# A change to a kernel

A Trainium2 kernel in raw Bass. Each change is traced through the code before it is run; then its result is given, and at the end why.

## The inputs

From the reference program:

~~~python
kernel_name = 'mk_flamingo_gated_d4_seqx_r8_41e615'
~~~

The reference program's inputs, by name, type and shape:

~~~text
x: float32 [4, 256, 256]
ctx_1024: float32 [4, 256, 128]
fside_BxSx2_0: float32 [4, 256, 2]
fside_BxS2xS2_0: float32 [4, 256, 256]
g_xattn: float32 [4]
g_ffn: float32 [4]
L0_xattn_in_proj_w: float32 [256, 128]
L0_xattn_conv_w: float32 [256, 4]
L0_xattn_conv_b: float32 [256]
L0_xattn_x_proj_w: float32 [40, 256]
L0_xattn_dt_proj_w: float32 [256, 8]
L0_xattn_dt_proj_b: float32 [256]
L0_xattn_A_log: float32 [256, 16]
L0_xattn_D: float32 [256]
L0_ffn_A: float32 [8, 64, 256]
L0_ffn_B: float32 [8, 256, 64]
L0_ffn_Wr: float32 [8, 256]
L0_ffn_br: float32 [8]
L1_xattn_Wq: float32 [256, 2048]
L1_xattn_Wk: float32 [128, 2048]
L1_xattn_Wv: float32 [128, 2048]
L1_xattn_Wo: float32 [2048, 256]
L1_xattn_gq: float32 [128]
L1_xattn_gk: float32 [128]
L1_ffn_w_gate: float32 [1024, 256]
L1_ffn_w_up: float32 [1024, 256]
L1_ffn_w_down: float32 [256, 1024]
L2_xattn_Wq: float32 [256, 256]
L2_xattn_Wkv: float32 [128, 512]
L2_xattn_Wout: float32 [256, 256]
L2_xattn_bout: float32 [256]
L2_ffn_gate_w: float32 [8, 256]
L2_ffn_w_up: float32 [8, 1024, 256]
L2_ffn_w_down: float32 [8, 256, 512]
L3_ffn_gate_w: float32 [256, 768]
L3_ffn_up_w: float32 [256, 768]
L3_ffn_down_w: float32 [768, 256]
L3_ffn_gate_scale: float32 [768]
L3_ffn_up_scale: float32 [768]
L3_ffn_down_scale: float32 [256]
~~~

## The kernel

This version passes the check below. Parts that the changes do not touch are left out, as marked.

~~~python
from contextlib import ExitStack
import numpy as np
import concourse.bass as bass
from concourse import mybir
ALU = mybir.AluOpType
ACT = mybir.ActivationFunctionType
AX = mybir.AxisListType
F32 = mybir.dt.float32
BF16 = mybir.dt.bfloat16
F16 = mybir.dt.float16
P = 128
NB, SEQ, DM = 4, 256, 256
NT = NB * SEQ // P
NTOK = NB * SEQ
DC = DM // P
CTX = 128
HALF = 512
# ... lines 18 to 25 left out
def await_count(engine, semaphore, value):
    if isinstance(value, int) and value <= 0:
        return
    engine.wait_ge(semaphore, value)
class Core:
    def __init__(self, nc, ctx, dram):
        self.nc, self.dram = nc, dram
        sb = lambda name, shape, dt=F32: ctx.enter_context(nc.sbuf_tensor(name, shape, dt))
        self.X = sb("X", [P, NT, DM])
        self.xn = sb("xn", [P, NT, DM])
        self.xnT = sb("xnT", [P, DC, NTOK])
# ... lines 37 to 39 left out
        self.ident = sb("ident", [P, P])
        self.identh = sb("identh", [P, P], BF16)
        self.ones = sb("ones", [P, P])
        self.eps = sb("eps", [P, 1])
# ... lines 44 to 52 stand in the diff
        self.wback = sb("wback", [P, 3])
    def hold_keys(self, ctx):
        sb = lambda name, shape, dt=F32: ctx.enter_context(self.nc.sbuf_tensor(name, shape, dt))
        self.keys, self.wvo = sb("keys", [P, 16, NTOK]), sb("wvo", [P, 16, DM])
        self.wk_half, self.ctxT_half = sb("wk_half", [P, 2, 16, P], F16), sb("ctxT_half", [P, 2, NTOK], F16)
# ... lines 58 to 65 left out
        sb = lambda name, shape, dt=F32: ctx.enter_context(self.nc.sbuf_tensor(name, shape, dt))
        self.wup, self.wdn = sb("wup", [P, 8, DC * 2 * HALF]), sb("wdn", [P, 8, HALF // P * DM])
    def hold_rounded(self, ctx):
        sb = lambda name, shape, dt=F32: ctx.enter_context(self.nc.sbuf_tensor(name, shape, dt))
        self.rounded_w = [sb(f"rounded_w{i}", [P, DC * FP_FF], dt) for i, dt in enumerate((F16, F16, BF16))]
        self.gs, self.us, self.ds = sb("gs", [P, FP_FF // P]), sb("us", [P, FP_FF // P]), sb("ds", [P, DM])
# ... lines 72 to 79 left out
class Stage:
    def __init__(self, core, name):
        self.core, self.nc, self.name = core, core.nc, name
# ... lines 83 to 95 left out
    def sb(self, name, shape, dt=F32):
        return self.stack.enter_context(self.nc.sbuf_tensor(f"{self.name}_{name}", shape, dt))
# ... lines 98 to 107 stand in the diff
                dve.wait_ge(self.stats_done, t + 1)
                dve.bn_aggr(c.meanvar[:, t, :], c.stats[:, t, :]).then_inc(self.aggr_done, 1)
        for h, tiles in enumerate(halves):
            cols = slice(tiles[0], tiles[-1] + 1)
            dve.wait_ge(self.root_done, h + 1)
            dve.reciprocal(c.rstd[:, cols], c.rstd[:, cols]).then_inc(self.rstd_done, 1)
            dve.wait_ge(self.rstd_done, h + 1)
            for t in tiles:
                dve.tensor_scalar(c.xn[:, t, :], c.X[:, t, :], c.meanvar[:, t, 0:1], c.rstd[:, t:t + 1],
                                  ALU.subtract, ALU.mult).then_inc(self.xn_ready, 1)
# ... lines 118 to 133 left out
    def norm_bring(self, act):
        c = self.core
        for h in range(2):
            act.wait_ge(self.turned, 4 * (h + 1))
            for k in range(DC):
                act.copy(c.xnT[:, k, h * HALF:(h + 1) * HALF], c.bank[:, 2 * k + h, :]).then_inc(self.xnT_ready, 1)
# ... lines 140 to 151 left out
def stage_ssm(core):
# ... lines 153 to 156 left out
    XR = 2 * NS + DR
# ... lines 158 to 160 left out
    with core.stage("ssm") as s:
# ... lines 162 to 174 left out
        x_rows = s.sb("x_rows", [XR, NTOK])
        rest = s.sb("rest", [2 * NS, NTOK])
        mid = s.sb("mid", [2 * NS, NTOK], BF16)
        parts = s.sb("parts", [96, NTOK], BF16)
        b_row = s.sb("b_row", [P, NROW, NTOK])
        drive = s.sb("drive", [P, 2, NTOK])
        state = s.sb("state", [P, 2, NTOK])
        seen = s.sb("seen", [P, 2, NTOK])
        small, is_small = s.sb("small", [P, CC, NTOK]), s.sb("is_small", [P, CC, NTOK], mybir.dt.uint8)
# ... lines 184 to 190 stand in the diff
                 "parts_ready", "du_ready", "c_done", "decay_ready", "drive_ready", "scanned",
                 "seen_ready", "summed", "silu_z_done", "y_ready", "y_turned", "added")
        S = {n: s.sem(n) for n in names}
        b_in = [s.sem(f"b_in{r}") for r in range(NROW)]
        bank = core.bank
# ... lines 196 to 198 left out
        with nc.Block() as block:
            @block.sync
            def _(sp):
                sp.dma_start(w_in[:, :], d["l0x_in"]).then_inc(S["w_s"], 16)
                sp.dma_start(ctxT[:, :], d["ctxT"]).then_inc(S["w_s"], 16)
                sp.dma_start(chan[:, :, :], d["l0x_chan"].rearrange("(c p) k -> p c k", p=P)).then_inc(S["w_s"], 16)
                sp.dma_start(w_dt2[2 * NS:XR, :], d["l0x_dt2"]).then_inc(S["w_s"], 16)
                for j, g in enumerate(("g_xattn", "g_ffn")):
                    sp.dma_start(raw_gates[:, 4 * j:4 * j + 4], d[g].partition_broadcast(P)).then_inc(S["gates_s"], 16)
                sp.dma_start(core.ident[:, :], d["ident"]).then_inc(S["x_s"], 16)
# ... lines 209 to 217 stand in the diff
                for n in range(NS):
# ... lines 219 to 222 left out
            def _(pe):
                pe.wait_ge(S["w_s"], 4 * 16)
# ... lines 225 to 247 left out
                pe.wait_ge(S["s_s"], 2 * 16)
# ... lines 249 to 264 left out
                pe.wait_ge(S["x_s"], 2 * 16)
# ... lines 266 to 271 left out
                for t in range(NT):
                    b, h = t // 2, t % 2
                    if t % 4 == 0:
                        pe.wait_ge(S["y_ready"], 3 + t // 4)
# ... lines 276 to 282 left out
            def _(act):
# ... lines 284 to 293 left out
                act.wait_ge(S["set_up"], 2)
                s.norm_root(act)
                act.wait_ge(S["rows_done"], 1)
                act.copy(two(x_rows[:, :]), bank[0:XR, 4:6, :]).then_inc(S["rows_ready"], 1)
                act.wait_ge(S["rows_ready"], 1)
                act.copy(parts[0:2 * NS, :], x_rows[0:2 * NS, :]).then_inc(S["parts_hi"], 1)
                act.wait_ge(S["w_s"], 4 * 16)
# ... lines 301 to 328 left out
                act.activation(silu_z[:, :, :], core.xn[:, :, :], ACT.Silu).then_inc(S["silu_z_done"], 1)
                act.wait_ge(S["gates_s"], 2 * 16)
                act.activation(core.gates[:, :], raw_gates[:, :], ACT.Tanh).then_inc(S["silu_z_done"], 1)
# ... lines 332 to 338 stand in the diff
                    pool.tensor_scalar(skip_diag[:, k, :], core.ident[:, :], skip[:, k, :], None, ALU.mult
# ... lines 340 to 357 left out
            def _(dve):
                steps = [0]
                def chain(ins):
                    steps[0] += 1
                    ins.then_inc(S["step"], 1)
                    dve.wait_ge(S["step"], steps[0])
                dve.memset(core.ones[:, :], 1.0).then_inc(S["set_up"], 1)
                dve.memset(core.eps[:, :], LN_EPS).then_inc(S["set_up"], 1)
                dve.wait_ge(S["w_s"], 4 * 16)
# ... lines 367 to 377 left out
                dve.wait_ge(S["x_s"], 2 * 16)
# ... lines 379 to 424 left out
                for k in range(CC):
                    dve.wait_ge(S["summed"], STEPS - CC + k + 1)
                    z = silu_z[:, :, :].rearrange("p (b c) n -> p c b n", c=CC)[:, k, :, :]
                    for h in range(2):
                        dve.tensor_tensor(batches(seen[:, k, h * HALF:(h + 1) * HALF]), batches(bank[:, 4 + 2 * k + h, :]),
                                          z[:, 2 * h:2 * h + 2, :], ALU.mult).then_inc(S["y_ready"], 1)
# ... lines 431 to 440 left out
def stage_lora_moe(core):
    nc, d = core.nc, core.dram
    NE, RANK = 8, 64
    ER = NE * RANK
    JC = ER // P
# ... lines 446 to 463 left out
        core.vo_in = s.sem("vo_in")
# ... lines 465 to 469 left out
        bank = core.bank
# ... lines 471 to 596 left out
                def chain(ins):
                    links[0] += 1
                    ins.then_inc(chained, 1)
                    dve.wait_ge(chained, links[0])
# ... lines 601 to 665 left out
def stage_attention_16(core):
    nc, d = core.nc, core.dram
    NH, HD = 16, 128
# ... lines 669 to 672 left out
    with core.stage("a16") as s:
# ... lines 674 to 701 left out
        S = {n: s.sem(n) for n in names}
        bank = core.bank
        gate = core.gates[:, 1:2]
        RING, PAIRS = 3, NH // 2
# ... lines 706 to 715 left out
        with nc.Block() as block:
# ... lines 717 to 730 left out
            def _(pe):
# ... lines 732 to 763 left out
                def spread_of(g):
                    pe.wait_ge(S["k_rows"], g + 1)
                    await_count(pe, S["key_ready"], 4 * g)
                    for j in range(4):
                        rows = slice(32 * j, 32 * (j + 1))
# ... lines 769 to 845 left out
                def mix(n, m, j):
# ... lines 847 to 849 left out
                    halves = (p_hi, p_lo)
# ... lines 851 to 869 left out
                def keep_busy(n):
                    for _ in range(n):
                        pe.matmul(bank[:, 0, :], wk[:, 0, 0, :], ctxT[:, 0, 0:HALF], start=True, stop=True)
# ... lines 873 to 1266 left out
def stage_bitnet(core):
    nc, d = core.nc, core.dram
    FF = 1024
# ... lines 1270 to 1273 left out
    with core.stage("bit") as s:
# ... lines 1275 to 1282 left out
        silu, up = s.sb("silu", [P, 2, HALF]), s.sb("up", [P, 2, HALF])
# ... lines 1284 to 1294 left out
        gate_up, silu_done, inter_ready, inter_turned, interT_ready = (s.sem(n) for n in (
            "gate_up", "silu_done", "inter_ready", "inter_turned", "interT_ready"))
        negated = s.sem("negated")
        up_done, h_copied = s.sem("up_done"), s.sem("h_copied")
        h_done, h_read, fq_ready, fq_turned, fqT_ready, out_done, added = (s.sem(n) for n in (
            "h_done", "h_read", "fq_ready", "fq_turned", "fqT_ready", "out_done", "added"))
        bank = core.bank
# ... lines 1302 to 1304 left out
        with nc.Block() as block:
# ... lines 1306 to 1310 left out
            def _(pe):
# ... lines 1312 to 1354 left out
                def down(t):
                    pe.wait_ge(fqT_ready, t + 1)
                    await_count(pe, added, t)
                    for j in range(FC):
                        last = pe.matmul(bank[:, 6, 0:DM], fqT[:, t % 2, j, :], w_down[:, j, :],
                                         start=j == 0, stop=j == FC - 1)
                    last.then_inc(out_done, 1)
# ... lines 1362 to 1447 left out
            def _(dve):
                steps = [0]
                def chain(ins):
                    steps[0] += 1
                    ins.then_inc(step, 1)
                    dve.wait_ge(step, steps[0])
                halves = [range(h * NT // 2, (h + 1) * NT // 2) for h in range(2)]
# ... lines 1455 to 1490 left out
                def butterflies(t):
                    dve.wait_ge(h_done, 2 * t + 2)
                    f0, f1 = fly[:, 0, :], fly[:, 1, :]
                    pair = lambda a, m: a.rearrange("p (a two b) -> p a two b", two=2, b=m * P)
# ... lines 1495 to 1521 left out
def stage_attention_32(core):
    nc, d = core.nc, core.dram
    NH, HD = 32, 8
# ... lines 1525 to 1534 left out
    VW = HD + 1
    QUAD = 4
    ROWS = P // QUAD
# ... lines 1538 to 1542 left out
    with core.stage("a32") as s:
# ... lines 1544 to 1560 left out
        values = s.sb("values", [P, NT, NH, VW])
# ... lines 1562 to 1570 left out
        S = {n: s.sem(n) for n in names}
        placed = [s.sem(f"placed{k}") for k in range(NSH)]
        bank = core.bank
# ... lines 1574 to 1581 left out
        with nc.Block() as block:
# ... lines 1583 to 1602 left out
            def _(pe):
# ... lines 1604 to 1632 left out
                def keep_busy(n, into):
                    for _ in range(n):
                        pe.matmul(bank[:, into, :], k_stack[:, 0, 0:P], k_stack[:, 0, 0:HALF], start=True, stop=True)
# ... lines 1636 to 1651 left out
                def products(f, i, into):
                    b, u = f // NQ, f % NQ
                    rows = slice(ROWS * i, ROWS * (i + 1))
# ... lines 1655 to 1675 left out
                def scores(f, p):
# ... lines 1677 to 1683 left out
                    for kt in range(2):
                        for j in range(2):
                            rows = slice(ROWS * (2 * p + j), ROWS * (2 * p + j + 1))
# ... lines 1687 to 1770 left out
            def _(act):
# ... lines 1772 to 1812 left out
                def exps(f, p):
# ... lines 1814 to 1816 left out
                    at = score_banks(f, p)
# ... lines 1818 to 1843 left out
            def _(pool):
# ... lines 1845 to 1848 left out
                pool.memset(values[:, :, :, HD:VW], 1.0).then_inc(S["values_one"], 1)
                def low(t):
                    pool.wait_ge(S["hi_ready"], t + 1)
                    for k in range(2):
                        src = roped[:, t % 2, k * DM:(k + 1) * DM].rearrange("p (h d) -> p h d", d=HD)
                        at = 2 if k else 1
# ... lines 1855 to 1874 left out
            def _(dve):
                steps = [0]
                def chain(ins):
                    steps[0] += 1
                    ins.then_inc(S["step"], 1)
                    dve.wait_ge(S["step"], steps[0])
# ... lines 1881 to 1918 left out
                at = lambda a, e: a.rearrange("p (h n two) -> p h n two", two=2, n=HD // 2)[:, :, :, e]
# ... lines 1920 to 1938 left out
                def top_pair(f, p):
# ... lines 1940 to 1943 left out
                    first, at = QUAD * (f % 2) + 2 * p, find_banks(f, p)
                    dve.tensor_reduce(tops[:, f // 2 % 3, :, first:first + 2].rearrange("p q h -> p h q"),
                                      bank[:, at:at + 2, :].rearrange("p h (q n) -> p h q n", q=2),
                                      AX.X, ALU.max).then_inc(S["top_done"], 1)
# ... lines 1948 to 1982 left out
def stage_moe(core):
    nc, d = core.nc, core.dram
    NE, FF = 8, 512
    JC = FF // P
    NTILE = (2 * NTOK + NE * (P - 1)) // P
    NSLOT = NTILE * P
    XBUF, YBUF = 4, 3
    PAIRS, TAGS = 2 * NT, 5
    FP_STEP = 5
    FP_CHUNKS = (DC, DC, FP_FF // P)
    with core.stage("moe") as s:
# ... lines 1994 to 2000 left out
        before, ones_h = s.sb("before", [P, P], BF16), s.sb("ones_h", [P, P], BF16)
        tiles, ends, bases = (s.sb(n, [P, NE]) for n in ("tiles", "ends", "bases"))
        ones8 = s.sb("ones8", [P, NE])
# ... lines 2004 to 2021 stand in the diff
        w_turn, ctx_turn = s.sb("w_turn", [P, DC, NTOK]), s.sb("ctx_turn", [P, NTOK])
        fp_low, fp_high = (s.sb(n, [P, DC * FP_FF], mybir.dt.float8e4) for n in ("fp_low", "fp_high"))
        fp_large = s.sb("fp_large", [P, DC * FP_FF], mybir.dt.uint8)
        fp_doubled = s.sb("fp_doubled", [P, DC * FP_FF], F16)
# ... lines 2026 to 2047 stand in the diff
            @block.sync
            def _(sp):
# ... lines 2050 to 2055 left out
                def load_fp(i):
                    if i >= 1:
                        sp.wait_ge(low_done, i)
                        sp.wait_ge(sized, i)
                        sp.wait_ge(halved, i)
# ... lines 2061 to 2078 stand in the diff
                pe.wait_ge(loaded, 2 * 16)
                pe.wait_ge(s.xnT_ready, 4)
                for c in range(DC):
                    for j in range(4):
                        last = pe.matmul(bank[32 * j:32 * (j + 1), 7, 0:SEQ], wR[:, c, :], core.xnT[:, c, j * SEQ:(j + 1) * SEQ],
# ... lines 2084 to 2107 left out
                last.then_inc(listed, 1)
                def turn_x(i):
                    pe.wait_ge(x_in[i % XBUF], 16 * (i // XBUF + 1))
                    if i >= 1:
                        pe.wait_ge(xT_ready, i)
                    for c in range(DC):
                        last = pe.transpose(bank[:, 5, c * P:(c + 1) * P], xs[:, i % XBUF, c * P:(c + 1) * P],
                                            core.ident[:, :])
                    last.then_inc(x_turned, 1)
                def up(i):
                    e = pe.value_load(owner[0:1, i:i + 1], min_val=0, max_val=NE - 1)
                    experts.append(e)
                    pe.wait_ge(xT_ready, i + 1)
# ... lines 2121 to 2143 stand in the diff
                        last = pe.matmul(bank[:, 6 + i % 2, 0:DM], aT[:, i % 2, j, :],
# ... lines 2145 to 2150 stand in the diff
                pe.wait_ge(weights_in, 2 * (NE - EARLY) * 16)
                up(0)
                turn_x(1)
                for i in range(NTILE):
                    if i + 1 < NTILE:
# ... lines 2156 to 2171 stand in the diff
                act.wait_ge(shifted, 1)
                act.activation(e8[:, :, :], lg[:, :, :], ACT.Exp).then_inc(exps, 1)
                def bring_x(i):
                    act.wait_ge(x_turned, i + 1)
                    if i >= 2:
                        act.wait_ge(up_done, i - 1)
                    act.copy(xT[:, i % 2, :, :], bank[:, 5, 0:DM].rearrange("p (c n) -> p c n", c=DC)
                             ).then_inc(xT_ready, 1)
                def silu_of(i):
                    act.wait_ge(up_done, i + 1)
# ... lines 2182 to 2202 stand in the diff
                        act.activation(fp_size[:, :], fp_w[:, :], ACT.Abs).then_inc(sized, 1)
                    if w < 3 and k == 2:
                        await_count(act, doubled, w)
                        act.activation(fp_high[:, :], fp_w[:, :], ACT.Copy, scale=0.5, saturate=False).then_inc(halved, 1)
                    if w < 3 and k == 3:
# ... lines 2208 to 2213 stand in the diff
                pool.memset(ones_h[:, :], 1.0).then_inc(consts, 1)
                pool.wait_ge(consts, 1)
                pool.affine_select(before[:, :], ones_h[:, :], [[1, P]], ALU.is_gt, 0.0, base=0, channel_multiplier=-1
                                   ).then_inc(consts, 1)
                pool.memset(ones8[:, :], 1.0).then_inc(consts, 1)
                pool.iota(number[:, :, :], [[1, NTILE], [0, NE]], base=0, channel_multiplier=0,
# ... lines 2220 to 2230 stand in the diff
                        pool.wait_ge(x_turned, i - XBUF + 1)
                    pool.indirect_dma_start(xs[:, i % XBUF, :], None, xn_rows,
# ... lines 2233 to 2251 stand in the diff
                        pool.tensor_scalar(fp_large[:, :], fp_size[:, :], 128.0, None, ALU.is_ge).then_inc(large_known, 1)
                    if i >= 1:
                        scatter(i - 1)
                scatter(NTILE - 1)
            @block.vector
            def _(dve):
                links = [0]
                def chain(ins):
                    links[0] += 1
                    ins.then_inc(chained, 1)
                    dve.wait_ge(chained, links[0])
# ... lines 2263 to 2304 left out
                halves = [slice(h * PAIRS // 2, (h + 1) * PAIRS // 2) for h in range(2)]
                for part in halves:
# ... lines 2307 to 2312 left out
                    dve.tensor_tensor(tagged[:, part, :, :],
                                      in_tile[:, part, :].unsqueeze(2).to_broadcast([P, PAIRS // 2, TAGS, NTILE]),
                                      values[:, part, :].unsqueeze(3).to_broadcast([P, PAIRS // 2, TAGS, NTILE]), ALU.mult
                                      ).then_inc(tags_ready, 1)
                chain(dve.tensor_tensor(past[:, :, :], number[:, :, :], ends[:, :].unsqueeze(1).to_broadcast([P, NTILE, NE]),
                                        ALU.is_ge))
                chain(dve.tensor_reduce(owner_f[:, :], past[:, :, :], AX.X, ALU.add))
# ... lines 2320 to 2348 stand in the diff
                                          ).then_inc(low_done, 1)
# ... lines 2350 to 2356 left out
                    if w == 3 and k < 2:
# ... lines 2358 to 2360 left out
                        chain(dve.tensor_reduce(core.amax_w[k][:, :], turned, AX.X, ALU.max, apply_absolute_value=True))
                        chain(dve.tensor_scalar(core.amax_w[k][:, :], core.amax_w[k][:, :], SQ_EPS, None, ALU.max))
                        dve.reciprocal(core.amax_w[k][:, :], core.amax_w[k][:, :])
                    if w == 3 and k == 2:
                        dve.wait_ge(scales_in, 3 * 16)
                        for g in (core.gs, core.us):
# ... lines 2367 to 2376 stand in the diff
    EPS, QMAX = 1e-6, 127.0
    CHUNKS = (DC, 1)
    with core.stage("sq") as s:
# ... lines 2380 to 2382 left out
        x_nat = [core.xn, a_nat]
# ... lines 2384 to 2401 left out
        silu = s.sb("silu", [P, NT, CTX])
# ... lines 2403 to 2407 left out
        x_int, w_int, x_turned, w_turned, x_back, w_back = (both(n) for n in (
# ... lines 2409 to 2411 left out
        silu_done, a_ready, a_turned, times = (s.sem(n) for n in (
            "silu_done", "a_ready", "a_turned", "times"))
        bank = core.bank
        gate = core.gates[:, 3:4]
        shape = lambda a: a.rearrange("p (b i) n -> p b i n", b=NB)
        rows = lambda r, row: row[:, :, :].unsqueeze(2).to_broadcast([P, NB, 2, wide(r)])
        half_bf = lambda b: bank[:, b, :].bitcast(BF16)
        XB, WB = ((4, 5), (6,)), ((6, 7), (7,))
# ... lines 2420 to 2425 stand in the diff
            def _(pe):
                s.norm_tensor(pe)
                pe.wait_ge(s.xnT_ready, 4)
                def quantised(r):
                    C = CHUNKS[r]
                    for k, (first, factors) in enumerate(((2, diag_inv), (0, diag))):
# ... lines 2432 to 2448 left out
                    pe.wait_ge(x_back[r], 1)
# ... lines 2450 to 2462 left out
                last.then_inc(a_turned, 1)
                quantised(1)
            @block.scalar
            def _(act):
                s.norm_scalar(act)
                def quantised(r):
                    C = CHUNKS[r]
# ... lines 2470 to 2477 left out
                    act.wait_ge(x_turned[r], 1)
                    act.copy(xqT[r][:, :, :], half_bf_banks(XB[r])).then_inc(x_back[r], 1)
                    act.wait_ge(w_turned[r], 1)
                    act.copy(wqT[r][:, :, :], half_bf_banks(WB[r])).then_inc(w_back[r], 1)
                    act.wait_ge(row_w[r], 1)
                    act.copy(w_scale_row[r][:, :].rearrange("p (h n) -> p h n", h=2), bank[:, 2:4, :]).then_inc(rowcopy_w[r], 1)
# ... lines 2484 to 2486 left out
                act.activation(silu[:, :, :], hidden[:, :, 0:CTX], ACT.Silu).then_inc(silu_done, 1)
# ... lines 2488 to 2499 left out
            def _(dve):
                steps = [0]
                def chain(ins):
                    steps[0] += 1
                    ins.then_inc(step, 1)
                    dve.wait_ge(step, steps[0])
# ... lines 2506 to 2509 left out
                def quantised(r, turned_x):
                    C = CHUNKS[r]
# ... lines 2512 to 2517 left out
                    at = lambda k: slice((k % C) * NB + k // C, (k % C) * NB + k // C + 1)
                    diagonals(diag_inv, NB * C, lambda k: inverse[r][:, at(k)]).then_inc(diag_s[r], 1)
                    diagonals(diag, NB * C, lambda k: smooth[r][:, at(k)]).then_inc(diag_s[r], 1)
# ... lines 2521 to 2541 left out
                def rescale(r, t, dst):
                    dve.wait_ge(product[r], t + 1)
# ... lines 2544 to 2550 stand in the diff
                    rescale(0, t, hidden[:, t, :]).then_inc(used[0], 1)
                dve.wait_ge(silu_done, 1)
                dve.tensor_tensor(a_nat[:, :, :], silu[:, :, :], hidden[:, :, CTX:DM], ALU.mult).then_inc(a_ready, 1)
                dve.wait_ge(a_turned, 1)
# ... lines 2555 to 2562 left out
def stage_fp8_ffn(core):
    nc, d = core.nc, core.dram
    FF = 768
    JC = FF // P
    with core.stage("fp8") as s:
        x_hi, x_lo = s.sb("x_hi", [P, DC, NTOK], F16), s.sb("x_lo", [P, DC, NTOK], F16)
        gs, us, ds = core.gs, core.us, core.ds
        silu, fuse = s.sb("silu", [P, 2, HALF]), s.sb("fuse", [P, 2, HALF])
# ... lines 2571 to 2575 left out
        gate_up, silu_done, fused, out_done, times, added = (s.sem(n) for n in (
            "gate_up", "silu_done", "fused", "out_done", "times", "added"))
        bank = core.bank
# ... lines 2579 to 2583 left out
        with nc.Block() as block:
            @block.tensor
            def _(pe):
# ... lines 2587 to 2600 left out
                for t in range(NT):
                    pe.wait_ge(f_lo, JC * (t // 4 + 1))
# ... lines 2603 to 2610 left out
            def _(act):
# ... lines 2612 to 2617 left out
                def silu_of(n):
# ... lines 2619 to 2621 left out
                    act.activation(silu[:, n % 2, :], bank[:, 4 + 2 * (n % 2), :], ACT.Silu,
                                   scale=gs[:, n % JC:n % JC + 1]).then_inc(silu_done, 1)
                def high_part(n):
                    act.wait_ge(fused, n + 1)
                    act.copy(part_of(0, n), fuse[:, n % 2, :]).then_inc(f_hi, 1)
                silu_of(0)
                for n in range(2 * JC):
# ... lines 2629 to 2631 left out
                    if n >= 1:
                        act.wait_ge(f_rested, n)
                        act.copy(part_of(1, n - 1), f_rest[:, (n - 1) % 2, :]).then_inc(f_mid, 1)
                act.wait_ge(f_rested, 2 * JC)
                act.copy(part_of(1, 2 * JC - 1), f_rest[:, 1, :]).then_inc(f_mid, 1)
# ... lines 2637 to 2645 left out
            def _(dve):
# ... lines 2647 to 2656 left out
                for n in range(2 * JC):
                    dve.wait_ge(silu_done, n + 1)
# ... lines 2659 to 2661 left out
                    dve.scalar_tensor_tensor(fuse[:, n % 2, :], bank[:, 5 + 2 * (n % 2), :],
                                             us[:, j:j + 1], silu[:, n % 2, :], ALU.mult, ALU.mult).then_inc(fused, 1)
# ... lines 2664 to 2678 left out
        core = Core(nc, ctx, dram)
# ... lines 2680 to 2771 left out
~~~

## The check

Each version is built for the chip and then run in the instruction-level simulator with its race detector on. The run must end, and the outputs must be finite and agree with the reference within bounds. A version can fail by a data race, a semaphore race, a deadlock, NaN or inf, wrong values, a read of memory that it has not written, or a refusal by the build. The simulator fills memory that was never written with NaN and refuses most reads of bytes that still belong to an earlier tile. The race detector takes semaphore waits and drains, with what follows from them, as order. Queue order serves between TensorE's matmuls and transposes, except in the row-tile case below; on another engine it does not order a compute instruction's write after an earlier compute instruction's read, whatever the distance. It also counts as data races, when nothing orders them, two engines on one PSUM bank and 32-partition quadrant, reads included; two matmuls from different row tiles of one tiling mode into one bank and quadrant; and two Pool instructions in which different Q7 cores both read or both write the same 16 partitions, the cores being counted from each operand's start partition. A wait on an engine's compute instruction covers its earlier compute instructions. Most reads of SBUF or PSUM bytes last written under another tensor's name are refused, padding included.

## Change 1, to the kernel above

~~~diff
--- before.py
+++ after.py
@@ -44,9 +44,7 @@
         self.gates = sb("gates", [P, 8])
         self.bank = ctx.enter_context(nc.psum_tensor("bank", [P, 8, HALF], F32))
         self.semaphores = []
-        self.xn_rows, self.x_rows = (nc.dram_tensor(n, [NTOK + P, DM], F32).ap() for n in ("moe_xn_rows", "moe_x_rows"))
-        self.dump_zero = nc.alloc_semaphore(name="dump_zero")
-        self.blank = sb("blank", [P, DM])
+        self.xn_rows = nc.dram_tensor("moe_xn_rows", [NTOK, DM], F32).ap()
     def hold_ternary(self, ctx):
         sb = lambda name, shape, dt=F32: ctx.enter_context(self.nc.sbuf_tensor(name, shape, dt))
         self.tern = [sb(f"tern{i}", [P, DC * BIT_FF], BF16) for i in range(3)]
@@ -98,10 +96,12 @@
     def sem(self, name):
         self.core.semaphores.append(self.nc.alloc_semaphore(name=f"{self.name}_{name}"))
         return self.core.semaphores[-1]
-    def norm_vector(self, dve):
+    def norm_vector(self, dve, complete=None):
         c = self.core
         halves = [range(h * NT // 2, (h + 1) * NT // 2) for h in range(2)]
-        for tiles in halves:
+        for h, tiles in enumerate(halves):
+            if complete is not None:
+                complete(h)
             for t in tiles:
                 dve.bn_stats(c.stats[:, t, :], c.X[:, t, :]).then_inc(self.stats_done, 1)
             for t in tiles:
@@ -184,7 +184,7 @@
         series = conv
         silu_z = s.sb("silu_z", [P, NT, DM])
         b_spill = nc.dram_tensor("ssm_b_spill", [NS, NTOK], F32).ap()
-        names = ("w_s", "x_s", "s_s", "gates_s", "set_up", "blank_set",
+        names = ("w_s", "x_s", "s_s", "gates_s", "set_up",
                  "in_done", "pad_ready", "padded_zero", "conv_done", "u_ready", "rows_done", "rows_ready",
                  "dt2_done", "abs_done", "e_ready", "positive_ready", "small_known", "delta_ready", "soft", "a_exp",
                  "a_ready", "step", "parts_hi", "banks_zero", "diag_ready", "b_spilled",
@@ -209,9 +209,6 @@
                 sp.dma_start(core.X[:, :, :], d["x"].rearrange("(t p) d -> p t d", p=P)).then_inc(S["x_s"], 16)
                 sp.dma_start(select3[:, :], d["select3"][:, NS * P:2 * NS * P]).then_inc(S["s_s"], 16)
                 sp.dma_start(core.identh[:, :], d["identh"]).then_inc(S["s_s"], 16)
-                sp.wait_ge(S["blank_set"], 1)
-                for rows in (core.xn_rows, core.x_rows):
-                    sp.dma_start(rows[NTOK:NTOK + P, :], core.blank[:, :]).then_inc(core.dump_zero, 16)
                 sp.wait_ge(S["rows_ready"], 1)
                 sp.dma_start(b_spill, x_rows[0:NS, :]).then_inc(S["b_spilled"], 16)
                 sp.wait_ge(S["b_spilled"], 16)
@@ -332,7 +329,6 @@
             @block.gpsimd
             def _(pool):
                 pool.memset(padded[:, :, :, 0:PAD], 0.0).then_inc(S["padded_zero"], 1)
-                pool.memset(core.blank[:, :], 0.0).then_inc(S["blank_set"], 1)
                 pool.wait_ge(S["w_s"], 4 * 16)
                 pool.wait_ge(S["x_s"], 2 * 16)
                 for k in range(CC):
@@ -2004,18 +2000,18 @@
         number, past = s.sb("number", [P, NTILE, NE]), s.sb("past", [P, NTILE, NE])
         owner_f, owner = s.sb("owner_f", [P, NTILE]), s.sb("owner", [P, NTILE], mybir.dt.int32)
         slot_f, tile_f, row_f = (s.sb(n, [P, PAIRS]) for n in ("slot_f", "tile_f", "row_f"))
-        row_number, dump = s.sb("row_number", [P, P]), s.sb("dump", [P, 1])
+        row_number, dump = s.sb("row_number", [P, P]), s.sb("dump", [P, NTILE])
         in_tile = s.sb("in_tile", [P, PAIRS, NTILE], BF16)
         in_row = s.sb("in_row", [P, PAIRS, P], BF16)
         values = s.sb("values", [P, PAIRS, TAGS], BF16)
         share_rest = s.sb("share_rest", [P, PAIRS])
         tagged = s.sb("tagged", [P, PAIRS, TAGS, NTILE], BF16)
-        token_f, empty = s.sb("token_f", [P, NTILE]), s.sb("empty", [P, NTILE])
-        token = s.sb("token", [P, NTILE], mybir.dt.uint32)
+        pair_f, token_f, empty = (s.sb(n, [P, NTILE]) for n in ("pair_f", "token_f", "empty"))
+        token, pair = (s.sb(n, [P, NTILE], mybir.dt.uint32) for n in ("token", "pair"))
         slot_share = s.sb("slot_share", [P, NTILE])
         wup, wdn = core.wup, core.wdn
         xs, xT = s.sb("xs", [P, XBUF, DM]), s.sb("xT", [P, 2, DC, P])
-        silu, act_f = s.sb("silu", [P, 2, FF]), s.sb("act_f", [P, 2, FF])
+        silu = s.sb("silu", [P, 2, FF])
         aT, y = s.sb("aT", [P, 2, JC, P]), s.sb("y", [P, YBUF, DM])
         FW = DC * FP_FF
         fp_w, fp_size = s.sb("fp_w", [P, FW]), s.sb("fp_size", [P, FW])
@@ -2026,22 +2022,31 @@
         fp_in, scales_in, sized, large_known, halved, doubled, low_done, rounded = (s.sem(n) for n in (
             "fp_in", "scales_in", "sized", "large_known", "halved", "doubled", "low_done", "rounded"))
         turn_in = s.sem("turn_in")
-        xn_rows, x_rows = core.xn_rows, core.x_rows
+        xn_rows = core.xn_rows
+        y_rows = nc.dram_tensor("moe_y_rows", [2 * NTOK + NTILE * P, DM], F32).ap()
+        second_rows, first_rows = core.xn, core.xnT
         loaded, logits, shifted, exps, chained = (s.sem(n) for n in ("loaded", "logits", "shifted", "exps", "chained"))
         padded, l_summed, l_brought = (s.sem(n) for n in ("padded", "l_summed", "l_brought"))
         weights_in, consts, chosen_ready, ranked, owner_ready, rows_known, tags_ready = (s.sem(n) for n in (
             "weights_in", "consts", "chosen_ready", "ranked", "owner_ready", "rows_known", "tags_ready"))
-        x_stored, xn_stored, listed, tokens_ready, shares_ready, scattered, x_back = (s.sem(n) for n in (
-            "x_stored", "xn_stored", "listed", "tokens_ready", "shares_ready", "scattered", "x_back"))
+        xn_stored, listed, tokens_ready, pairs_ready, shares_ready = (s.sem(n) for n in (
+            "xn_stored", "listed", "tokens_ready", "pairs_ready", "shares_ready"))
+        scattered = [s.sem(f"scattered{k}") for k in range(YBUF)]
+        core.y_back = [s.sem(f"y_back{h}") for h in range(2)]
         x_in = [s.sem(f"x_in{k}") for k in range(XBUF)]
-        x_turned, xT_ready, up_done, silu_done, mixed, a_turned, aT_ready, down_done, y_ready = (s.sem(n) for n in (
-            "x_turned", "xT_ready", "up_done", "silu_done", "mixed", "a_turned", "aT_ready", "down_done", "y_ready"))
+        x_turned, xT_ready, up_done, silu_done, mixed, down_done, y_ready = (s.sem(n) for n in (
+            "x_turned", "xT_ready", "up_done", "silu_done", "mixed", "down_done", "y_ready"))
         bank = core.bank
         lgp = bank[:, 4, 0:2 * P].rearrange("p (h j r) -> p j h r", h=2, j=4)[:, :, :, 0:NE]
         rankp = bank[:, 5, 0:NT * NE].rearrange("p (t e) -> p t e", e=NE)
         countp = bank[:, 6, 0:NE]
         listp = bank[:, 7, 0:TAGS * NTILE].rearrange("p (g i) -> p g i", g=TAGS)
         gate = core.gates[:, 6:7]
+        def fp_step(i):
+            return divmod(i - 1, FP_STEP) if i >= 1 else (NTILE, 0)
+        def all_scattered(engine):
+            for k in range(YBUF):
+                engine.wait_ge(scattered[k], 16 * len(range(k, NTILE, YBUF)))
         def twice(w):
             return fp_doubled[:, :] if w < 2 else fp_doubled[:, :].bitcast(BF16)
         with nc.Block() as block:
@@ -2061,18 +2066,23 @@
                     n = ("l3_gate", "l3_up", "l3_down")[i]
                     sp.dma_start(fp_w[:, :].rearrange("p (c f) -> p c f", c=FP_CHUNKS[i]),
                                  d[n].rearrange("(c p) f -> p c f", p=P)).then_inc(fp_in, 16)
+                sp.wait_ge(x_turned, 1)
+                load_fp(0)
                 sp.dma_start(w_turn[:, :, :], d["l3x_wT"].rearrange("(c p) n -> p c n", p=P)).then_inc(turn_in, 16)
                 sp.dma_start(ctx_turn[:, :], d["ctxT"]).then_inc(turn_in, 16)
-                load_fp(0)
                 sp.dma_start(core.gs[:, :], d["l3_gate_scale"]).then_inc(scales_in, 16)
                 sp.dma_start(core.us[:, :], d["l3_up_scale"]).then_inc(scales_in, 16)
                 sp.dma_start(core.ds[:, :], d["l3_down_scale"].partition_broadcast(P)).then_inc(scales_in, 16)
                 for w in (1, 2):
                     load_fp(w)
-                sp.wait_ge(scattered, 16 * NTILE)
-                sp.dma_start(core.X[:, :, :], x_rows[0:NTOK, :].rearrange("(t p) n -> p t n", p=P)).then_inc(x_back, 16)
                 sp.wait_ge(scales_in, 3 * 16)
-                sp.wait_ge(x_back, 16)
+                all_scattered(sp)
+                for h in range(2):
+                    for c in range(DC):
+                        k = 2 * h + c
+                        sp.dma_start(first_rows[:, c, h * HALF:(h + 1) * HALF].rearrange("p (i n) -> p i n", i=2),
+                                     y_rows[2 * k * P:2 * (k + 1) * P, :].rearrange("(i p) n -> p i n", p=P)
+                                     ).then_inc(core.y_back[h], 16)
             @block.tensor
             def _(pe):
                 s.norm_tensor(pe)
@@ -2121,23 +2131,16 @@
                     if i >= 2:
                         pe.wait_ge(mixed, i - 1)
                     for m in range(2):
-                        for c in range(DC):
-                            last = pe.matmul(bank[:, 2 * (i % 2) + m, :], xT[:, i % 2, c, :],
-                                             wup[:, bass.ds(e, 1), c * 2 * FF + m * FF:c * 2 * FF + (m + 1) * FF]
-                                             .rearrange("p e f -> p (e f)"),
-                                             start=c == 0, stop=c == DC - 1)
+                        for b in range(JC):
+                            for c in range(DC):
+                                at = c * 2 * FF + m * FF + b * P
+                                last = pe.matmul(bank[:, 2 * (i % 2) + m, b * P:(b + 1) * P],
+                                                 wup[:, bass.ds(e, 1), at:at + P].rearrange("p e f -> p (e f)"),
+                                                 xT[:, i % 2, c, :], start=c == 0, stop=c == DC - 1)
                     last.then_inc(up_done, 1)
-                def turn_a(i):
-                    pe.wait_ge(mixed, i + 1)
-                    if i >= 1:
-                        pe.wait_ge(aT_ready, i)
-                    for j in range(JC):
-                        last = pe.transpose(bank[:, 4, j * P:(j + 1) * P], act_f[:, i % 2, j * P:(j + 1) * P],
-                                            core.ident[:, :])
-                    last.then_inc(a_turned, 1)
                 def down(i):
                     e = experts[i]
-                    pe.wait_ge(aT_ready, i + 1)
+                    pe.wait_ge(mixed, i + 1)
                     if i >= 2:
                         pe.wait_ge(y_ready, i - 1)
                     for j in range(JC):
@@ -2145,6 +2148,10 @@
                                          wdn[:, bass.ds(e, 1), j * DM:(j + 1) * DM].rearrange("p e f -> p (e f)"),
                                          start=j == 0, stop=j == JC - 1)
                     last.then_inc(down_done, 1)
+                def keep_busy(n):
+                    for _ in range(n):
+                        pe.matmul(bank[:, 4, :], core.ident[:, :], core.xnT[:, 0, 0:HALF], start=True, stop=True)
+                keep_busy(4)
                 experts = []
                 pe.wait_ge(owner_ready, 1)
                 turn_x(0)
@@ -2156,16 +2163,12 @@
                         up(i + 1)
                     if i + 2 < NTILE:
                         turn_x(i + 2)
-                    turn_a(i)
-                    if i >= 1:
-                        down(i - 1)
-                down(NTILE - 1)
+                    down(i)
             @block.scalar
             def _(act):
-                act.dma_start(x_rows[0:NTOK, :].rearrange("(t p) n -> p t n", p=P), core.X[:, :, :]).then_inc(x_stored, 16)
                 s.norm_root(act)
                 act.wait_ge(s.xn_ready, NT)
-                act.dma_start(xn_rows[0:NTOK, :].rearrange("(t p) n -> p t n", p=P), core.xn[:, :, :]).then_inc(xn_stored, 16)
+                act.dma_start(xn_rows.rearrange("(t p) n -> p t n", p=P), core.xn[:, :, :]).then_inc(xn_stored, 16)
                 s.norm_bring(act)
                 act.wait_ge(l_summed, 1)
                 act.copy(l_rows[:, :], bank[:, 7, 0:SEQ]).then_inc(l_brought, 1)
@@ -2182,21 +2185,15 @@
                     if i >= 2:
                         act.wait_ge(mixed, i - 1)
                     act.activation(silu[:, i % 2, :], bank[:, 2 * (i % 2), :], ACT.Silu).then_inc(silu_done, 1)
-                def bring_a(i):
-                    act.wait_ge(a_turned, i + 1)
-                    if i >= 2:
-                        act.wait_ge(down_done, i - 1)
-                    act.copy(aT[:, i % 2, :, :], bank[:, 4, :].rearrange("p (c n) -> p c n", c=JC)).then_inc(aT_ready, 1)
                 bring_x(0)
                 bring_x(1)
                 silu_of(0)
                 for i in range(NTILE):
                     if i + 2 < NTILE:
                         bring_x(i + 2)
-                    bring_a(i)
                     if i + 1 < NTILE:
                         silu_of(i + 1)
-                    w, k = i // FP_STEP, i % FP_STEP
+                    w, k = fp_step(i)
                     if w < 3 and k == 1:
                         act.wait_ge(fp_in, 16 * (w + 1))
                         await_count(act, large_known, w)
@@ -2208,6 +2205,11 @@
                         act.wait_ge(halved, w + 1)
                         await_count(act, rounded, w)
                         act.activation(twice(w), fp_high[:, :], ACT.Copy, scale=2.0).then_inc(doubled, 1)
+                all_scattered(act)
+                for h in range(2):
+                    act.dma_start(second_rows[:, 4 * h:4 * h + 4, :],
+                                  y_rows[NTOK + 4 * h * P:NTOK + 4 * (h + 1) * P, :].rearrange("(t p) n -> p t n", p=P)
+                                  ).then_inc(core.y_back[h], 16)
             @block.gpsimd
             def _(pool):
                 pool.memset(wR[:, :, :], 0.0).then_inc(padded, 1)
@@ -2220,11 +2222,11 @@
                           allow_small_or_imprecise_dtypes=True).then_inc(consts, 1)
                 pool.iota(row_number[:, :], [[1, P]], base=0, channel_multiplier=0,
                           allow_small_or_imprecise_dtypes=True).then_inc(consts, 1)
-                pool.iota(dump[:, :], [[0, 1]], base=NTOK + 1, channel_multiplier=1,
+                pool.iota(dump[:, :], [[P, NTILE]], base=2 * NTOK + 1, channel_multiplier=1,
                           allow_small_or_imprecise_dtypes=True).then_inc(consts, 1)
                 pool.iota(values[:, :, 0], [[0, PAIRS]], base=1, channel_multiplier=1,
                           allow_small_or_imprecise_dtypes=True).then_inc(consts, 1)
-                pool.iota(values[:, :, 1].rearrange("p (k t) -> p k t", k=2), [[0, 2], [1, NT]], base=0, channel_multiplier=0,
+                pool.iota(values[:, :, 1], [[P, PAIRS]], base=0, channel_multiplier=0,
                           allow_small_or_imprecise_dtypes=True).then_inc(consts, 1)
                 def fetch(i):
                     if i >= XBUF:
@@ -2233,19 +2235,17 @@
                                             bass.IndirectOffsetOnAxis(token[:, i:i + 1], 0)).then_inc(x_in[i % XBUF], 16)
                 def scatter(i):
                     pool.wait_ge(y_ready, i + 1)
-                    await_count(pool, scattered, 16 * i)
-                    pool.indirect_dma_start(x_rows, bass.IndirectOffsetOnAxis(token[:, i:i + 1], 0),
-                                            y[:, i % YBUF, :], None, compute_op=ALU.add).then_inc(scattered, 16)
-                pool.wait_ge(core.dump_zero, 2 * 16)
+                    pool.indirect_dma_start(y_rows, bass.IndirectOffsetOnAxis(pair[:, i:i + 1], 0),
+                                            y[:, i % YBUF, :], None).then_inc(scattered[i % YBUF], 16)
                 pool.wait_ge(xn_stored, 16)
                 pool.wait_ge(tokens_ready, 1)
                 for i in range(XBUF):
                     fetch(i)
-                pool.wait_ge(x_stored, 16)
+                pool.wait_ge(pairs_ready, 1)
                 for i in range(NTILE):
                     if i + XBUF < NTILE:
                         fetch(i + XBUF)
-                    w, k = i // FP_STEP, i % FP_STEP
+                    w, k = fp_step(i)
                     if w < 3 and k == 3:
                         pool.wait_ge(sized, w + 1)
                         await_count(pool, rounded, w)
@@ -2320,29 +2320,30 @@
                 chain(dve.tensor_scalar(owner_f[:, :], owner_f[:, :], float(NE - 1), None, ALU.min))
                 dve.tensor_copy(owner[:, :], owner_f[:, :]).then_inc(owner_ready, 1)
                 dve.wait_ge(listed, 1)
-                chain(dve.tensor_scalar(token_f[:, :], listp[:, 1, :], float(P), None, ALU.mult))
-                chain(dve.tensor_tensor(token_f[:, :], token_f[:, :], listp[:, 0, :], ALU.add))
-                chain(dve.tensor_scalar(empty[:, :], token_f[:, :], 0.0, dump[:, 0:1], ALU.is_equal, ALU.mult))
-                chain(dve.scalar_tensor_tensor(token_f[:, :], empty[:, :], -1.0, token_f[:, :], ALU.add, ALU.add))
-                dve.tensor_copy(token[:, :], token_f[:, :]).then_inc(tokens_ready, 1)
-                chain(dve.tensor_copy(slot_share[:, :], listp[:, 2, :]))
-                chain(dve.tensor_tensor(slot_share[:, :], slot_share[:, :], listp[:, 3, :], ALU.add))
-                dve.tensor_tensor(slot_share[:, :], slot_share[:, :], listp[:, 4, :], ALU.add).then_inc(shares_ready, 1)
+                tag_sum = lambda a, b: listp[:, a:b, :].rearrange("p g i -> p i g")
+                chain(dve.tensor_reduce(pair_f[:, :], tag_sum(0, 2), AX.X, ALU.add))
+                chain(dve.tensor_scalar(token_f[:, :], pair_f[:, :], NTOK + 0.5, -float(NTOK), ALU.is_ge, ALU.mult))
+                chain(dve.scalar_tensor_tensor(token_f[:, :], token_f[:, :], -1.0, pair_f[:, :], ALU.add, ALU.add))
+                dve.tensor_scalar(token[:, :], token_f[:, :], 0.0, None, ALU.max).then_inc(tokens_ready, 1)
+                chain(dve.scalar_tensor_tensor(empty[:, :], pair_f[:, :], 0.0, dump[:, :], ALU.is_equal, ALU.mult))
+                chain(dve.scalar_tensor_tensor(pair_f[:, :], empty[:, :], -1.0, pair_f[:, :], ALU.add, ALU.add))
+                dve.tensor_copy(pair[:, :], pair_f[:, :]).then_inc(pairs_ready, 1)
+                dve.tensor_reduce(slot_share[:, :], tag_sum(2, 5), AX.X, ALU.add).then_inc(shares_ready, 1)
                 dve.wait_ge(shares_ready, 1)
                 def mix(i):
                     dve.wait_ge(silu_done, i + 1)
                     if i >= 2:
-                        dve.wait_ge(a_turned, i - 1)
-                    dve.tensor_tensor(act_f[:, i % 2, :], bank[:, 2 * (i % 2) + 1, :], silu[:, i % 2, :], ALU.mult
-                                      ).then_inc(mixed, 1)
+                        dve.wait_ge(down_done, i - 1)
+                    dve.tensor_tensor(aT[:, i % 2, :, :].rearrange("p j n -> p (j n)"), bank[:, 2 * (i % 2) + 1, :],
+                                      silu[:, i % 2, :], ALU.mult).then_inc(mixed, 1)
                 def bring_y(i):
                     dve.wait_ge(down_done, i + 1)
                     if i >= YBUF:
-                        dve.wait_ge(scattered, 16 * (i - YBUF + 1))
+                        dve.wait_ge(scattered[i % YBUF], 16 * (i // YBUF))
                     dve.tensor_scalar(y[:, i % YBUF, :], bank[:, 6 + i % 2, 0:DM], slot_share[:, i:i + 1], None, ALU.mult
                                       ).then_inc(y_ready, 1)
                 def round_step(i):
-                    w, k = i // FP_STEP, i % FP_STEP
+                    w, k = fp_step(i)
                     if w < 3 and k == 2:
                         dve.wait_ge(fp_in, 16 * (w + 1))
                         dve.tensor_scalar(fp_low[:, :], fp_w[:, :], 240.0, -240.0, ALU.min, ALU.max, saturate=False
@@ -2367,10 +2368,9 @@
                             dve.tensor_scalar(g[:, :], g[:, :], 1.0 / X_SCALE, None, ALU.mult)
                 for i in range(NTILE):
                     mix(i)
-                    if i >= 2:
-                        bring_y(i - 2)
+                    if i >= 1:
+                        bring_y(i - 1)
                     round_step(i)
-                bring_y(NTILE - 2)
                 bring_y(NTILE - 1)
 def stage_smooth_quant(core):
     nc, d = core.nc, core.dram
@@ -2420,6 +2420,8 @@
         with nc.Block() as block:
             @block.sync
             def _(sp):
+                for h in range(2):
+                    sp.wait_ge(core.y_back[h], 3 * 16)
                 sp.dma_start(w_nat[0][:, :, :], d["l3x_w"].rearrange("(t p) n -> p t n", p=P)).then_inc(w_in, 16)
                 sp.dma_start(w_nat[1][:, :, :], d["ctx"].rearrange("(t p) n -> p t n", p=P)).then_inc(c_in, 16)
             @block.tensor
@@ -2544,7 +2546,13 @@
                     b = t // 2
                     return dve.scalar_tensor_tensor(dst, bank[:, t % 2, 0:DM], x_scale[r][:, t:t + 1],
                                                     w_scale_row[r][:, b * DM:(b + 1) * DM], ALU.mult, ALU.mult)
-                s.norm_vector(dve)
+                def complete(h):
+                    part = core.X[:, 4 * h:4 * h + 4, :]
+                    dve.wait_ge(core.y_back[h], 3 * 16)
+                    chain(dve.tensor_tensor(part.rearrange("p (c i) n -> p c (i n)", c=DC), part.rearrange("p (c i) n -> p c (i n)", c=DC),
+                                            core.xnT[:, :, h * HALF:(h + 1) * HALF], ALU.add))
+                    chain(dve.tensor_tensor(part, part, core.xn[:, 4 * h:4 * h + 4, :], ALU.add))
+                s.norm_vector(dve, complete)
                 dve.wait_ge(s.xnT_ready, 4)
                 quantised(0, core.xnT[:, :, :].rearrange("p c (b n) -> p (c b) n", b=NB))
                 for t in range(NT):
~~~

### Trace

**1. Hunks.**
- Core: `xn_rows` shrinks to [1024, 256]; `x_rows`, `dump_zero` and `blank` go.
- `norm_vector` gains `complete(h)`.
- ssm: the blank memset and its DMAs go.
- moe buffers: `dump` is [P,23], `pair_f`/`pair` are new, `act_f` goes, and DRAM `y_rows` [4992,256] is new. `xn` and `xnT` become landing buffers.
- moe semaphores: `scattered` x3, `y_back` x2, `pairs_ready`.
- SP: `load_fp(0)` moves behind `x_turned`; the final loads change.
- PE: `up` swaps operands, `turn_a` goes, `keep_busy` uses bank 4, `down(i)` comes one tile earlier.
- ACT: the X store and `bring_a` go; final loads are added.
- Pool: iotas change, and scatter becomes plain.
- DVE: index arithmetic, `mix` into `aT`, `bring_y` one tile earlier.
- sq: waits on `y_back`; `complete` adds two parts to X.

**2. Removed waits.** `dump_zero` guarded DRAM dump rows that no longer exist. `x_stored`/`x_back` guarded X's round trip; X now stays in SBUF. `a_turned`/`aT_ready` guarded `act_f`, bank 4 and `aT`; only `aT` remains, covered in step 5.

**3. Indices.** NTILE = 3064//128 = 23. `values[:,:,0]` = p+1 ≤ 128 and `values[:,:,1]` = 128·j ≤ 1920 = 15·128, both exact in bf16. So `pair_f` = 128j+p+1 in 1..2048, with 0 for an empty slot. With j = 8k+t, the row is 1024k+128t+p. Token: from 1025 up, -1024 is added, then -1; an empty slot gives -1, and `ALU.max` with 0 makes it 0. Every token is 0..1023, inside the smaller `xn_rows`. Empty pair: `dump` = 2049+p+128i, minus 1, reaches 2048+127+2816 = 4991, the last row of 4992. Every destination is distinct. `listp` uses 5·23 = 115 columns; `tag_sum` gives [P,23,g], reduced over X into [P,23] fp32. One PSUM input each, legal for VectorE. Dependent steps are chained: `pair_f` is overwritten only after the chained `token_f` and `empty` reads. `pair` precedes `pairs_ready`, which Pool awaits before any scatter.

**4. The swapped `up`.** Output columns b·128.. of bank 2(i%2)+m take `wup[..., at:at+P]` as stationary [128,128] and `xT[:, i%2, c, :]` as moving [128,128]. `at` = c·1024+m·512+b·128 matches the old layout. The result is hidden unit b·128+p by token. Question: does `start` at b=1 destroy b=0? It clears bits over the whole bank, not data (the Trainium skill, PSUM), and c is innermost, so b=0 is already summed. `mix` writes `aT` flat as (j n), and `down` uses `aT[:, i%2, j, :]` with `wdn` block j; the contraction agrees. The stationary operand now has a register offset along the free axis. The skill states no bar to that; the same form already served as moving operand.

**5. Ring hazards.** `up(i)` waits `mixed` ≥ i-1, so mix(i-2) and, through `silu_done`, the silu read are over. `mix(i)` waits `down_done` ≥ i-1, so down(i-2) has read `aT[i%2]`. `down(i)` waits `mixed` i+1 and `y_ready` i-1, clearing bank 6+i%2. Bank 7 still holds `listp` until the share reduce; down(1) waits `mixed` 2, after `dve.wait_ge(shares_ready, 1)`.

**6. Could the pipeline stall?** First trips: up(0), turn_x(1), up(1), turn_x(2), down(0) needs mix(0). DVE mix(0), mix(1), bring_y(0) needs down(0). mix(2) needs down(0). down(2) needs bring_y(0), already past. Middle: down(10) needs `y_ready` 9, from bring_y(8) in DVE trip 9. bring_y(10) in trip 11 waits `scattered[1]` ≥ 48, i.e. scatters 1, 4, 7; scatter(7) runs in Pool trip 8, whose fetch(12) waits `x_turned` 9. Last: bring_y(21) in trip 22, bring_y(22) after, scatter(22) after that. It drains.

**7. The shifted rounding.** `fp_step(0)` = (23,0) matches no branch. i=1..22 gives (0,0)..(4,1), so w=3,k=2 still occurs at i=18. All four engines use it. DVE k=4 at i=5 needs ACT at i=4: bring_x(6) and silu_of(5) need mixed ≥ 4 only. Pool's k=3 at i=4 needs sized from ACT i=2. No cycle. `load_fp(0)` waits `x_turned` 1, from turn_x(0), which stands before PE's weights wait and needs only the first fetch.

**8. Scatter semaphores.** Scatter i+3 follows bring_y(i+3), which waited for scatter i on the same slot, so increments of one semaphore never overlap. bring_y(3) waits 16, bring_y(22) waits 16·7 = 112 (scatters 1..19). Totals 8, 8, 7 sum to 23. Is the lack of order between scatters in different slots a DRAM race? By step 3 the row sets are disjoint, even for empty slots, and nothing accumulates any more. If the detector took the whole tensor it would object, but the bytes do not overlap.

**9. `keep_busy`.** It writes bank 4, where the logits lay. It follows the `listed` matmuls, which need tags made by DVE after it read `lgp`. ACT's `e8` reads SBUF `lg`. `ident` and `xnT` are both written, and `xnT_ready` 4 was awaited. The old transposes there are ordered by the same path.

**10. Landing in `xn`/`xnT`.** Readers of `xnT` (router, keep_busy) precede down(22) on PE; every scatter follows it or an earlier one, and scattered[1] covers scatter 22. The `xn_stored` read of `xn` was awaited by Pool before fetching. All pair rows 0..2047 are scattered before either load, so no unwritten DRAM is read. First rows: k=2h+c, tiles 4h+2c+i land at `xnT[:, c, h*512+i*256]`; `complete` views X as (c i) with the same order, [P,2,512] each. Second rows land tile for tile. `y_back[h]` gets two SP and one ACT increment, 48, exactly the awaited value.

**11. sq.** `complete(h)` is chained before `bn_stats`. The loop rewriting `xn` starts after both halves, and `norm_bring` overwrites `xnT` only after `turned`, which follows `xn_ready`. `chain` is defined above the call. SP waits for `y_back` before its loads, which nothing in that wait depends on. Stage-exit code is left out; `core.vo_in` is made by `s.sem` and kept on `core` in the same way.

**12. Space.** SBUF drops by 1 KiB of `blank` and 4 KiB of `act_f`, against about 0.3 KiB added.

**13. Weighing.** No fault emerged. The riskiest new access is the set of unordered scatters into `y_rows`; the iota `[[P, NTILE]], base=2 * NTOK + 1` closes it by giving every empty slot its own row. The forecast is that the version passes.

Verdict before the run: it passes the check (chance of passing: 84 in 100).

### Result

The version was refused by the build.

~~~text
AssertionError: a register-held lhsT / LDWEIGHTS address is not supported with float32 operands
  line 2703, in build: stage_moe(core)
  line 2086, in stage_moe: @block.tensor
  line 2159, in _: up(0)
  line 2137, in up: last = pe.matmul(bank[:, 2 * (i % 2) + m, b * P:(b + 1) * P],
~~~

## Trying a fix

The build refuses a stationary operand (`lhsT`) whose address is held in a register while its dtype is float32. Line 2137 is the matmul in `up`, reached from `up(0)` at line 2159. Its second operand is `wup[:, bass.ds(e, 1), at:at + P]`; `e` comes from `pe.value_load`, and `wup` is allocated F32. Step 4 saw this register offset and judged it harmless because the same form had served as moving operand. The swap of operands in `up` is what set the error off. A repair that keeps float32 operands has to put a fixed address in the stationary place. With `xT` there, tokens lie on partitions again, so the product needs `act_f` and a transpose before `down`. Staging each expert's weights would cost 8 KiB per partition a buffer. `down` already has fixed `aT` as stationary.

~~~diff
--- before.py
+++ after.py
@@ -2012,5 +2012,5 @@
         wup, wdn = core.wup, core.wdn
         xs, xT = s.sb("xs", [P, XBUF, DM]), s.sb("xT", [P, 2, DC, P])
-        silu = s.sb("silu", [P, 2, FF])
+        silu, act_f = s.sb("silu", [P, 2, FF]), s.sb("act_f", [P, 2, FF])
         aT, y = s.sb("aT", [P, 2, JC, P]), s.sb("y", [P, YBUF, DM])
         FW = DC * FP_FF
@@ -2035,6 +2035,6 @@
         core.y_back = [s.sem(f"y_back{h}") for h in range(2)]
         x_in = [s.sem(f"x_in{k}") for k in range(XBUF)]
-        x_turned, xT_ready, up_done, silu_done, mixed, down_done, y_ready = (s.sem(n) for n in (
-            "x_turned", "xT_ready", "up_done", "silu_done", "mixed", "down_done", "y_ready"))
+        x_turned, xT_ready, up_done, silu_done, mixed, a_turned, aT_ready, down_done, y_ready = (s.sem(n) for n in (
+            "x_turned", "xT_ready", "up_done", "silu_done", "mixed", "a_turned", "aT_ready", "down_done", "y_ready"))
         bank = core.bank
         lgp = bank[:, 4, 0:2 * P].rearrange("p (h j r) -> p j h r", h=2, j=4)[:, :, :, 0:NE]
@@ -2132,14 +2132,21 @@
                         pe.wait_ge(mixed, i - 1)
                     for m in range(2):
-                        for b in range(JC):
-                            for c in range(DC):
-                                at = c * 2 * FF + m * FF + b * P
-                                last = pe.matmul(bank[:, 2 * (i % 2) + m, b * P:(b + 1) * P],
-                                                 wup[:, bass.ds(e, 1), at:at + P].rearrange("p e f -> p (e f)"),
-                                                 xT[:, i % 2, c, :], start=c == 0, stop=c == DC - 1)
+                        for c in range(DC):
+                            last = pe.matmul(bank[:, 2 * (i % 2) + m, :], xT[:, i % 2, c, :],
+                                             wup[:, bass.ds(e, 1), c * 2 * FF + m * FF:c * 2 * FF + (m + 1) * FF]
+                                             .rearrange("p e f -> p (e f)"),
+                                             start=c == 0, stop=c == DC - 1)
                     last.then_inc(up_done, 1)
+                def turn_a(i):
+                    pe.wait_ge(mixed, i + 1)
+                    if i >= 1:
+                        pe.wait_ge(aT_ready, i)
+                    for j in range(JC):
+                        last = pe.transpose(bank[:, 4, j * P:(j + 1) * P], act_f[:, i % 2, j * P:(j + 1) * P],
+                                            core.ident[:, :])
+                    last.then_inc(a_turned, 1)
                 def down(i):
                     e = experts[i]
-                    pe.wait_ge(mixed, i + 1)
+                    pe.wait_ge(aT_ready, i + 1)
                     if i >= 2:
                         pe.wait_ge(y_ready, i - 1)
@@ -2164,4 +2171,5 @@
                     if i + 2 < NTILE:
                         turn_x(i + 2)
+                    turn_a(i)
                     down(i)
             @block.scalar
@@ -2186,4 +2194,9 @@
                         act.wait_ge(mixed, i - 1)
                     act.activation(silu[:, i % 2, :], bank[:, 2 * (i % 2), :], ACT.Silu).then_inc(silu_done, 1)
+                def bring_a(i):
+                    act.wait_ge(a_turned, i + 1)
+                    if i >= 2:
+                        act.wait_ge(down_done, i - 1)
+                    act.copy(aT[:, i % 2, :, :], bank[:, 4, :].rearrange("p (c n) -> p c n", c=JC)).then_inc(aT_ready, 1)
                 bring_x(0)
                 bring_x(1)
@@ -2192,4 +2205,5 @@
                     if i + 2 < NTILE:
                         bring_x(i + 2)
+                    bring_a(i)
                     if i + 1 < NTILE:
                         silu_of(i + 1)
@@ -2334,7 +2348,7 @@
                     dve.wait_ge(silu_done, i + 1)
                     if i >= 2:
-                        dve.wait_ge(down_done, i - 1)
-                    dve.tensor_tensor(aT[:, i % 2, :, :].rearrange("p j n -> p (j n)"), bank[:, 2 * (i % 2) + 1, :],
-                                      silu[:, i % 2, :], ALU.mult).then_inc(mixed, 1)
+                        dve.wait_ge(a_turned, i - 1)
+                    dve.tensor_tensor(act_f[:, i % 2, :], bank[:, 2 * (i % 2) + 1, :], silu[:, i % 2, :], ALU.mult
+                                      ).then_inc(mixed, 1)
                 def bring_y(i):
                     dve.wait_ge(down_done, i + 1)
~~~

Every printed register-held weight slice in `up` and `down` is now a moving operand, as in the passing kernel. `turn_a(i)` precedes `down(i)`; `bring_a(i)` needs no later PE work, so the earlier `down` and `bring_y` stay without a cycle. The restored 4 KiB `act_f` fitted before. What may still show is a second fault that the build error hid: the unordered scatters into disjoint rows, `y_back` across the stage exit, or two more semaphores. Chance of passing: 77 in 100.

The patched version passed the check.

The run confirms that the build accepts the patched version and that the check finds no second fault, so the scatters, `y_back` and the extra semaphores that the forecast named pass it too. The patched version was not run on a chip. The patch cures the fault for the check. It gives up the swapped operands of `up`, with `mix` writing `aT` directly, and keeps the rest of the change.

## Why change 1 failed

The deciding rule is that a float32 matmul may not take its stationary operand from an address held in a register. It comes from the builder's message. The refusal falls on the first such matmul, with `m`, `b` and `c` all 0, before any ordering of the run matters. Before the change `xT[:, i % 2, c, :]`, at an address fixed at build time, stood as lhsT and protected the indexed `wup`, which was rhs.

On a chip. The build refuses this version, so no program exists and nothing reaches a chip.

The trace in hindsight. Step 4 went wrong. It closed its own question with "The skill states no bar to that; the same form already served as moving operand." That takes finding no bar for a permission, and treats lhsT and rhs as interchangeable. Every register-indexed matmul operand printed in the old kernel stood as rhs, so the passing code gave no evidence for the new place. The code showed the facts to set side by side: `bass.ds(e, 1)` in the lhsT place, `e` from `value_load`, and `wup` float32 by the default of `sb`. That the builder refuses the combination is printed only in its message.

Step 7 is also loose where it says that `bring_x(6)` and `silu_of(5)` "need mixed ≥ 4 only". `bring_x(6)` waits for `x_turned` 7 and `up_done` 5, and `silu_of(5)` also for `up_done` 6. No cycle follows from that, and the patched version ran to its end with the shifted `fp_step`. The same step is wrong that "All four engines use it": `fp_step` is called on three engines, ACT, Pool and DVE, and neither SP nor PE calls it. This too leads to no fault.

To carry over. When a change swaps the operands of a matmul, check whether a register-held index such as `bass.ds(e, 1)` lands in lhsT, and with which dtype: the builder refuses it for float32, although the same access is accepted as rhs.
